# A change to a kernel

A Trainium2 kernel in raw Bass. Each change is traced through the code before it is run; then its result is given, and at the end why.

## The inputs

The reference program's inputs, by name, type and shape:

~~~text
x: float32 [32, 256, 128]
adj: float32 [32, 256, 256]
L0_gnn_w_se: float32 [3, 128]
L0_gnn_b_se: float32 [3]
L0_gnn_conv1_w: float32 [128, 128, 1]
L0_gnn_bn1_g: float32 [128]
L0_gnn_bn1_b: float32 [128]
L0_gnn_bn1_m: float32 [128]
L0_gnn_bn1_v: float32 [128]
L0_gnn_conv2_w: float32 [128, 128, 17]
L0_gnn_bn2_g: float32 [128]
L0_gnn_bn2_b: float32 [128]
L0_gnn_bn2_m: float32 [128]
L0_gnn_bn2_v: float32 [128]
L0_gnn_w_msg: float32 [128, 128]
L0_gnn_b_msg: float32 [128]
L0_gnn_w_ih: float32 [384, 256]
L0_gnn_b_ih: float32 [384]
L0_gnn_w_hh: float32 [384, 128]
L0_gnn_b_hh: float32 [384]
~~~

## The kernel

This version passes the check below. Parts that the changes do not touch are left out, as marked.

~~~python
from contextlib import ExitStack
import numpy as np
import concourse.bass as bass
from concourse import mybir
ALU = mybir.AluOpType
ACT = mybir.ActivationFunctionType
F32 = mybir.dt.float32
F32R = mybir.dt.float32r
P = 128
B = 32
N = 256
TAPS = 17
PAD = 8
EPS = 1e-5
GB = 8
NG = B // GB
C = GB * N
PH = 4
NI = N // PH
J = (N + 2 * PAD) // PH
JP = PAD // PH
CH = 512
NC = C // CH
MB = N // P
NB = CH // P
TG = TAPS // 4
SL = GB * J
QS = SL // NC
RUN = QS - 4 * JP
KIND = 16
Q = GB // 4
MW = P + 4
# ... lines 33 to 35 left out
HQ = QS // 2
# ... lines 37 to 50 left out
ISD1, ISD2, SC1, SC2, SH1, SH2, TM1, TM2, BR, BZ, BH, NSC2 = range(12)
NVEC = 12
W1, HHR, HHZ, HHN, ICR, ICZ, ICN, IMR, IMZ, IMN = range(10)
# ... lines 54 to 57 left out
def build(nc, xt_d, xn_d, adj_d, first_d, wsm_d, wcv_d, idn_d, bmsg_d, out_d):
    with ExitStack() as ctx:
        def sb(name, shape, dt=F32):
            return ctx.enter_context(nc.sbuf_tensor(name, shape, dt))
        def sem(name):
            return ctx.enter_context(nc.semaphore(name))
# ... lines 64 to 67 left out
        xn = sb("xn", [P, C // P, P])
        adj = sb("adj", [P, 2, 2, MB, N])
        H = sb("H", [P, PH, SL])
        EF = sb("EF", [P, 2, 11, QS])
# ... lines 72 to 77 left out
        w_hi, w_lo = w_hl[:, 0], w_hl[:, 1]
# ... lines 79 to 84 left out
        S = sb("S", [P, Q, MB, 4, 4])
        sq3, sq, sqn = sb("sq3", [P, MB * 4, 3]), sb("sq", [P, MB * 4, 1]), sb("sqn", [P, MB * 4, 1])
        U = sb("U", [P, 2, MB, 4, 32], F32R)
        LR = sb("LR", [P, 2, N], F32R)
# ... lines 89 to 94 left out
        A = [z[:, 0], r[:, 0], z[:, 1], r[:, 1]]
        stats = first[:, 0:96].rearrange("p (n s) -> p n s", s=6)
        mv = first[:, 96:P].rearrange("p (n s) -> p n s", s=2)
        rstd = mv[:, :, 1]
        shift = mv[:, :, 0].rearrange("p (n s) -> p n s", s=NB)
        pconst = sb("pconst", [P, 5])
        ef = EF[:, :, :, :].rearrange("p u a b -> p (u a b)")
        P1 = hn
        E_all = ef[:, 0:4 * SL].rearrange("p (c j) -> p c j", c=4)
        F_one = ef[:, 4 * SL:5 * SL]
        w_rest = ef[:, 0:(NW - NF) * P]
        taps = xn
        tapsum = [x[:, i * CH:(i + 1) * CH].rearrange("p (g o) -> p g o", g=TG) for i in range(4)]
        tapsum3 = tapsum[1]
        tapsum.append(hn[:, 0, :].rearrange("p (g o) -> p g o", g=TG))
        last_tap = z[:, 1, 0:P].rearrange("p (g o) -> p g o", g=1)
        bmsg = z[0:2, 1, P:P + MW]
        w_hhr = z[:, 1, CH - P:CH]
        bank = [ctx.enter_context(nc.psum_tensor(f"bank{i}", [P, CH], F32)) for i in range(8)]
        conv1_bank = bank[0]
        msg_bank = [bank[1], bank[7]]
        lr_bank = [bank[6], bank[5]]
        turn_bank = [bank[6], bank[6], bank[6], bank[1]]
# ... lines 118 to 123 stand in the diff
        lr_first_bank = [bank[5], bank[1]]
        msg_first_bank = [bank[i] for i in (1, 0, 2, 3, 4, 5, 1, 2)]
        x_loaded = [sem(f"x_loaded{k}") for k in range(NC)]
        xs_loaded = [sem(f"xs_loaded{s}") for s in range(2)]
        xn_loaded = [sem(f"xn_loaded{k}") for k in range(NC)]
        adj_loaded = [sem(f"adj_loaded{s}") for s in range(2)]
        out_stored = [sem(f"out_stored{k}") for k in range(NC)]
        bias_loaded, taps_loaded = sem("bias_loaded"), sem("taps_loaded")
        first_loaded, gatesw_loaded = sem("first_loaded"), sem("gatesw_loaded")
        warm_ready = sem("warm_ready")
        pconst_ready, eps_added, pool_step = sem("pconst_ready"), sem("eps_added"), sem("pool_step")
        vec_ready, setup_step = sem("vec_ready"), sem("setup_step")
        whi_ready, small_ready, gatesw_ready = sem("whi_ready"), sem("small_ready"), sem("gatesw_ready")
        tapsum_ready, cwhi_ready, cw_ready = sem("tapsum_ready"), sem("cwhi_ready"), sem("cw_ready")
        xhi_ready, x_ready = sem("xhi_ready"), sem("x_ready")
        conv1_done, h_ready = sem("conv1_done"), sem("h_ready")
        rows_step, rows_ready = sem("rows_step"), sem("rows_ready")
        lr_done, lr_ready = sem("lr_done"), sem("lr_ready")
        msg_done, msg_ready = sem("msg_done"), sem("msg_ready")
        dist_done, exp_ready, a_ready = sem("dist_done"), sem("exp_ready"), sem("a_ready")
        nmp_done, mhi_ready, m_ready = sem("nmp_done"), sem("mhi_ready"), sem("m_ready")
        d_ready, vahi_ready, va_ready = sem("d_ready"), sem("vahi_ready"), sem("va_ready")
# ... lines 146 to 154 left out
        idn4_ready, eps_ready = sem("idn4_ready"), sem("eps_ready")
# ... lines 156 to 160 left out
        gx_done, rhn_done, in_done, z_done = sem("gx_done"), sem("rhn_done"), sem("in_done"), sem("z_done")
        r_ready, hn_ready, z_ready, n_ready = sem("r_ready"), sem("hn_ready"), sem("z_ready"), sem("n_ready")
        gated_ready, narg_ready, diff_ready, f_ready = (
            sem("gated_ready"), sem("narg_ready"), sem("diff_ready"), sem("f_ready"))
        shift_ready, act_out_ready = sem("shift_ready"), sem("act_out_ready")
        turn_done, y_ready = sem("turn_done"), sem("y_ready")
        stats_ready, mv_ready, rstd_ready, out_ready = (
            sem("stats_ready"), sem("mv_ready"), sem("rstd_ready"), sem("out_ready"))
# ... lines 169 to 171 left out
        def nodes(t, b, mb):
            return t[:, b * N + mb * P:b * N + (mb + 1) * P]
        def both_blocks(bank):
            return bank[:, 0:MB * MW].rearrange("p (m c) -> p m c", m=MB)
        def part(t, s, k):
            return t[:, s, k * QS:(k + 1) * QS]
# ... lines 178 to 185 left out
        def pair_sums(t, k):
            if k < 2:
                at = k * (3 * HQ)
                return (T_hi if t is m_hi else T_lo)[:, k].rearrange("p k m -> p (k m)")[:, at:at + CH]
# ... lines 190 to 209 left out
            return ap.bitcast(F32)
        @block.sync
        def _(sp):
            def load_x(g, k):
                sp.dma_start(chunk(x, k), xt_d[g, :, k * CH:(k + 1) * CH]).then_inc(x_loaded[k], 16)
            def load_xs(g, k):
                sp.dma_start(xs[:, k % 2], xt_d[g, :, k * CH:(k + 1) * CH]).then_inc(xs_loaded[k % 2], 16)
            def load_xn(g, k):
                sp.dma_start(xn[:, NB * k:NB * k + NB, :],
                             xn_d[g, :, NB * k:NB * k + NB, :]).then_inc(xn_loaded[k], 16)
            def load_adj(g, pair):
                sp.dma_start(adj[:, pair % 2], adj_d[g, pair]).then_inc(adj_loaded[pair % 2], 16)
            def store(g, k):
                sp.wait_ge(out_ready, 4 * g + k + 1)
                sp.dma_start(out_d[g, :, NB * k:NB * k + NB, :],
                             xn[:, NB * k:NB * k + NB, :]).then_inc(out_stored[k], 16)
            def store_last(g):
                def rows(a, b):
                    return out_d[g, :, a:b, :], xn[:, a:b, :]
                sp.wait_ge(out_ready, 4 * g + 1)
                sp.dma_start(*rows(0, NB)).then_inc(out_stored[0], 16)
                for k in (1, 2):
# ... lines 232 to 241 stand in the diff
            sp.dma_start(first[:, :], first_d[:, :]).then_inc(first_loaded, 16)
            sp.dma_start(bmsg, bmsg_d[:, :]).then_inc(bias_loaded, 16)
            sp.dma_start(taps[:, :, :], wcv_d[:, 0:TAPS - 1, :]).then_inc(taps_loaded, 16)
            sp.dma_start(last_tap, wcv_d[:, TAPS - 1:TAPS, :]).then_inc(taps_loaded, 16)
            sp.dma_start(idn[:, :], idn_d[:, :]).then_inc(idn_loaded, 16)
            sp.dma_start(w_hhr, wsm_d[:, 0:P]).then_inc(hhr_loaded, 16)
            load_adj(0, 0)
            load_adj(0, 1)
            sp.wait_ge(cw_ready, 4)
            sp.wait_ge(tsum_ready, 1)
            load_x(0, 0)
            load_x(0, 2)
            load_adj_late(0, 2)
            sp.wait_ge(tw_ready, 1)
            load_x(0, 1)
            sp.wait_ge(cw_ready, 6)
            load_x(0, 3)
            sp.wait_ge(slot_diff, 4)
            sp.dma_start(w_rest, wsm_d[:, P:]).then_inc(gatesw_loaded, 16)
            load_adj_late(0, 3)
            sp.wait_ge(tw_ready, 2)
            for k in range(NC):
                load_xn(0, k)
            sp.wait_ge(msg_done, 8)
            for s in range(2):
                load_xs(1, s)
            def group(g, more):
                for s in range(2):
                    sp.wait_ge(a_ready, 8 * g + 2 * s + 6)
                    load_adj(g + 1, s)
                for k in range(NC):
                    sp.wait_ge(diff_ready, 4 * g + k + 1)
                    load_x(g + 1, k)
                    if k < 2:
                        sp.wait_ge(msg_done, 8 * g + 2 * k + 10)
                        load_xs(g + 1, k + 2)
                if more:
                    for s in range(2):
                        sp.wait_ge(msg_done, 8 * g + 2 * s + 14)
# ... lines 281 to 285 left out
                for k in range(NC):
                    sp.wait_ge(out_stored[k], 16 * g + 16)
                    load_xn(g + 1, k)
            with sp.Fori(0, NG - 2) as g:
# ... lines 290 to 292 left out
            for k in range(NC):
                sp.wait_ge(out_stored[k], 16 * NG + (16 if k == NC - 1 else 0))
        @block.tensor
        def _(pe):
            def mm(out, lhs, rhs, start=False, stop=False):
                return nc.tensor.matmul(out, lhs, rhs, start=start, stop=stop, skip_group_check=True)
            def three(out, w_h, w_l, v_h, v_l, start, stop):
                mm(out, w_h, v_h, start=start)
                mm(out, w_h, v_l)
                return mm(out, w_l, v_h, stop=stop)
# ... lines 303 to 305 left out
            def conv1(g, k):
# ... lines 307 to 309 left out
                three(conv1_bank[:, :], w_hi[:, W1, :], w_lo[:, W1, :], chunk(x_hi, k), chunk(x_lo, k),
                      True, True).then_inc(conv1_done, 1)
            def spread(bank, cols, start):
                rows = bmsg_r[:, :].rearrange("p (o d) -> p o d", o=1).broadcast_to([P, cols // MW, MW])
                return mm(bank[:, 0:cols].rearrange("p (m c) -> p m c", c=MW), ones_r[:, :], rows, start=start)
            def messages(g, b, first=False):
# ... lines 316 to 321 left out
                bank, k = msg_first_bank[b] if first else msg_bank[b % 2], b // 2
                out = both_blocks(bank)
                src = xr[:, k] if first else xs[:, k % 2]
                if first:
                    spread(bank, MB * MW, True)
# ... lines 327 to 333 left out
            def turn_rows(g, q, first=False):
# ... lines 335 to 338 left out
                for i in range(2):
                    for mb in range(MB):
                        last = nc.tensor.transpose(out[:, i * N + mb * P:i * N + (mb + 1) * P],
                                                   f32(U[:, i, mb]).rearrange("p b k -> p (b k)"), idn[:, :])
                last.then_inc(lr_done, 1)
            def distances(g, q, first=False):
# ... lines 345 to 350 left out
                for mb in range(MB):
                    for i in range(4):
                        rows = slice(32 * i, 32 * i + KIND)
                        last = mm(dist_bank[i][:, mb * N:(mb + 1) * N], LR[rows, 0, mb * P:(mb + 1) * P],
                                  LR[rows, 1, :], start=True, stop=True)
                        if mb == MB - 1:
                            last.then_inc(dist_done, 1)
            def gather(g, b, first):
# ... lines 359 to 367 left out
                for mb in range(MB):
                    last = mm(nmp_bank[:, :].rearrange("p (n b) -> p b n", b=2)[:, b % 2], msg[:, b, mb, :],
                              A[b % 4][:, mb * N:(mb + 1) * N], start=(b % 2 == 0 and mb == 0), stop=(mb == MB - 1))
                last.then_inc(nmp_done, 1)
            def third(g, i):
                n = (3, 5, 7, 8)[i]
                bank = dist_bank[(0, 1, 0, 0)[i]][:, CH // 2 * (i == 3):CH // 2 * (i == 3) + CH // 2]
# ... lines 375 to 377 left out
                for wh, wl, s in taps:
# ... lines 379 to 382 left out
                    last = three(bank, wh, wl, vh, vl, s == 0, False)
                last.then_inc(third_done, 1)
            def halves(n, extra, bank):
                slot, f = PRODUCTS[n][0:2]
                i = THIRD[slot]
                out = bank[:, :].rearrange("p (x h b) -> p h x b", h=2, b=2)
                for t in range(TG + extra):
# ... lines 390 to 393 left out
                    else:
                        at = (1 + t % 2) * HQ + 2 * m
                        vh, vl = (v[:, i, :, at:at + RUN // 2].rearrange("p k (m b) -> p k m b", b=2)
                                  for v in (T_hi, T_lo))
                    last = three(out[:, t % 2].rearrange("p (k m) b -> p k m b", k=NC), cw_hi[:, w, :], cw_lo[:, w, :],
                                 vh, vl, False, t == TG + extra - 1)
                last.then_inc(conv2_done, 1)
            def conv2(g, n, first):
# ... lines 402 to 431 left out
                for t in range(TG + extra):
# ... lines 433 to 438 left out
                    last = three(out[:, :], cw_hi[:, w, :], cw_lo[:, w, :], vh, vl, n in SHARED and t == 0,
# ... lines 440 to 497 left out
            def gates(g, k, last):
                xk, mk, ck = ((f(a, k), f(b, k)) for f, a, b in ((chunk, x_hi, x_lo), (pair_sums, m_hi, m_lo), (chunk, c_hi, c_lo)))
                def part(out, w, v, start=False, stop=False):
                    return three(out[:, :], w_hi[:, w, :], w_lo[:, w, :], v[0], v[1], start, stop)
                pe.wait_ge(x_ready, 4 * g + k + 1)
                if k >= 1:
                    pe.wait_ge(r_ready, 4 * g + k)
                part(r_bank, HHR, xk, start=True)
                if k >= 1:
                    pe.wait_ge(hn_ready, 4 * g + k)
                part(hn_bank, HHN, xk, start=True, stop=True)
                if k >= 1:
                    pe.wait_ge(z_ready, 4 * g + k)
                part(z_bank, HHZ, xk, start=True).then_inc(gx_done, 1)
# ... lines 512 to 516 left out
                part(r_bank, IMR, mk)
                if k >= 1:
                    part(r_bank, ICR, ck, stop=True).then_inc(rhn_done, 1)
                if k == NC - 1 and not last:
                    conv1(g + 1, k)
                part(z_bank, IMZ, mk)
                if k >= 1:
                    pe.wait_ge(narg_ready, 4 * g + k)
                part(in_bank, IMN, mk, start=True)
# ... lines 526 to 529 left out
                if k == 0:
                    pe.wait_ge(c_ready, 4 * g + 4)
                    part(r_bank, ICR, ck, stop=True).then_inc(rhn_done, 1)
                part(in_bank, ICN, ck, stop=True).then_inc(in_done, 1)
                if k == 0 and not last:
                    conv1(g + 1, k)
                part(z_bank, ICZ, ck, stop=True).then_inc(z_done, 1)
            def turn(g, k, last):
                pe.wait_ge(f_ready, 4 * g + k + 1)
                if k == 2 and not last:
                    pe.wait_ge(lr_ready, 2 * g + 3)
                elif k in (1, 2):
                    pe.wait_ge(y_ready, 4 * g + k)
                elif k == NC - 1 and not last:
                    pe.wait_ge(msg_ready, 8 * g + 15)
                for j in range(NB):
                    turned = nc.tensor.transpose(turn_bank[k][:, j * P:(j + 1) * P],
                                                 r[:, k % 2, j * P:(j + 1) * P], idn[:, :])
                turned.then_inc(turn_done, 1)
            def gates_final(g):
                k = NC - 1
                xk, mk, ck = ((f(a, k), f(b, k)) for f, a, b in ((chunk, x_hi, x_lo), (pair_sums, m_hi, m_lo), (chunk, c_hi, c_lo)))
                def part(out, w, v, start=False, stop=False):
                    return three(out[:, :], w_hi[:, w, :], w_lo[:, w, :], v[0], v[1], start, stop)
                pe.wait_ge(r_ready, 4 * g + k)
                part(r_bank, HHR, xk, start=True)
                part(r_bank, IMR, mk)
                pe.wait_ge(hn_ready, 4 * g + k)
                part(hn_bank, HHN, xk, start=True, stop=True)
                part(r_bank, ICR, ck, stop=True).then_inc(rhn_done, 1)
                turn(g, k - 1, True)
                pe.wait_ge(narg_ready, 4 * g + k)
# ... lines 562 to 570 stand in the diff
                pe.wait_ge(xn_loaded[k], 16 * g + 16)
                for h in range(2):
                    for j in range(2 * h, 2 * h + 2):
                        mm(turn_final_bank[j][:, j * P:(j + 1) * P], idn4[:, :], xn[:, NB * k + j, :],
                           start=(j != 1))
                for h in range(2):
                    pe.wait_ge(f_ready, 4 * g + k + 1 + h)
                    for j in range(2 * h, 2 * h + 2):
                        turned = mm(turn_final_bank[j][:, j * P:(j + 1) * P], r[:, k % 2, j * P:(j + 1) * P], idn[:, :],
                                    stop=(j != 0))
                    turned.then_inc(turn_done, 1)
            def gru_stage(g, last):
                for k in range(NC):
                    if last and k == NC - 1:
                        gates_final(g)
                        turn_final(g)
                    else:
                        gates(g, k, last)
                        if k >= 1:
                            turn(g, k - 1, last)
                    if not last:
                        messages(g + 1, 2 * k)
                        messages(g + 1, 2 * k + 1)
            def warm(out, n, blocks):
                rows = ones_r[:, :].rearrange("p (o d) -> p o d", o=1).broadcast_to([P, blocks, P])
                for _ in range(n):
                    mm(out[:, 0:blocks * P], ones_r[:, :], rows, start=True, stop=True)
# ... lines 598 to 616 left out
        def _(act):
            def v(c):
                return vec[:, c:c + 1]
# ... lines 620 to 628 left out
            def relu1(g, k, first=False):
# ... lines 630 to 632 left out
                nc.scalar.activation(dst, src, ACT.Relu, bias=v(SH1), scale=v(SC1)).then_inc(h_ready, 1)
# ... lines 634 to 638 left out
            def set_bias(g, b):
# ... lines 640 to 643 left out
                rows = bias_rows[:, :].rearrange("p (o d) -> p o d", o=1).broadcast_to([P, MB, MW])
                nc.scalar.activation(both_blocks(msg_bank[b % 2]), rows, ACT.Copy).then_inc(bias_set, 1)
# ... lines 646 to 665 left out
            def h3_hi(g, k):
                act.wait_ge(h_ready, 4 * g + k + 1)
                nc.scalar.activation(early(ec_hi, H3, 1, k)[:, 0], part(H, 3, k), ACT.Copy).then_inc(h3hi_ready, 1)
# ... lines 669 to 698 left out
            def pre(g, i):
                act.wait_ge(third_done, 4 * g - 3 + i)
                act.wait_ge(copy_ready, 6 * g + 2 * i + 2)
                src = dist_bank[i][:, 0:CH // 2].rearrange("p (x o b) -> p x o b", o=1, b=2).broadcast_to([P, CH // 4, 2, 2])
                nc.scalar.activation(shared_bank[:, :].rearrange("p (x h b) -> p x h b", h=2, b=2), src,
                                     ACT.Copy).then_inc(pre_ready, 1)
            def half(g, side, first):
                act.wait_ge(conv2_done, NP * g + SIDES[side] + 1)
                nc.scalar.activation(P1[:, side, :], side_bank[side][:, :], ACT.Identity, bias=v(SH2),
# ... lines 708 to 711 left out
            def normalise_rows(g, k):
                act.wait_ge(shift_ready, 4 * g + k + 1)
                for n in range(NB * k, NB * k + NB):
                    last = nc.scalar.activation(xn[:, n, :], xn[:, n, :], ACT.Identity,
                                                bias=shift[:, k, n - NB * k:n - NB * k + 1], scale=rstd[:, n:n + 1])
                last.then_inc(out_ready, 1)
            def mix_stage(g, first):
                if first:
                    slot_high(E1, E_all[:, 1], elow_ready, 1)
                    act.wait_ge(hhr_loaded, 16)
                    nc.scalar.activation(w_hi[:, 1, :], w_hhr, ACT.Copy).then_inc(whi_ready, 1)
                    half(g, 0, first)
# ... lines 724 to 730 left out
                    half(g, 1, first)
# ... lines 732 to 775 left out
                half(g, 0, first)
                late_hi_f(g, 2)
                pre(g, 0)
                operands(g, 1)
                half(g, 1, first)
                late_hi_f(g, 3)
                shared(g, 1, 0)
                shared(g, 1, 1)
                pre(g, 1)
                sums_hi(g, 0)
                normalise_rows(g - 1, 0)
                normalise_rows(g - 1, 1)
                weights(g, 4)
                weights(g, 5)
                weights(g, 6)
                weights(g, 7)
                sums_hi(g, 1)
                keep_thirds(g)
                relu2(g, 0)
                normalise_rows(g - 1, 2)
                normalise_rows(g - 1, 3)
                relu2(g, 1)
                sums_hi(g, 2)
                relu2(g, 2)
                sums_hi(g, 3)
# ... lines 801 to 806 stand in the diff
                    last = nc.scalar.activation(xn[:, n, :], src, ACT.Identity, bias=shift[:, k, j:j + 1],
                                                scale=rstd[:, n:n + 1])
                last.then_inc(act_out_ready, 1)
            def gru_stage(g, last):
                for k in range(NC):
                    final = last and k == NC - 1
                    if not last:
                        split_x(g + 1, k, False)
                        if k == 0:
                            set_bias(g + 1, 0)
                        set_bias(g + 1, 2 * k + 1)
                        if k == NC - 1:
                            operands(g + 1, 0)
                    act.wait_ge(rhn_done, 4 * g + k + 1)
                    nc.scalar.activation(r[:, k % 2, :], r_bank[:, :], ACT.Tanh, bias=v(BR), scale=0.5).then_inc(r_ready, 1)
                    nc.scalar.activation(hn[:, k % 2, :], hn_bank[:, :], ACT.Identity, bias=v(BH),
                                         scale=0.5).then_inc(hn_ready, 1)
                    if not last and k in (1, 2):
                        late_hi(g + 1, k - 1)
                    if not last:
                        relu1(g + 1, k)
                        h3_hi(g + 1, k)
                    if not final:
                        act.wait_ge(z_done, 4 * g + k + 1)
                        nc.scalar.activation(z[:, k % 2, :], z_bank[:, :], ACT.Tanh, bias=v(BZ),
                                             scale=0.5).then_inc(z_ready, 1)
                    act.wait_ge(narg_ready, 4 * g + k + 1)
                    nc.scalar.activation(hn[:, k % 2, :], hn[:, k % 2, :], ACT.Tanh,
                                         bias=cst[:, BIN:BIN + 1]).then_inc(n_ready, 1)
                    if not last:
                        message(g + 1, 2 * k)
                        d_hi(g + 1, k)
                        if k < NC - 1:
                            set_bias(g + 1, 2 * k + 2)
                        message(g + 1, 2 * k + 1)
# ... lines 842 to 855 stand in the diff
            act.wait_ge(first_loaded, 16)
            nc.scalar.activation(w_hi[:, 0, :], w_first, ACT.Copy).then_inc(whi_ready, 1)
            sums = cw_hi[:, TAPS:, :].rearrange("p (s g) o -> p s g o", g=TG)
            def sum_hi(s):
                nc.scalar.activation(sums[:, s], tapsum[s], ACT.Copy, scale=-1.0 if s == 2 else 1.0).then_inc(cwhi_ready, 1)
            def tap_hi(f):
                dst, src = (t[:, 0:TAPS - 1, :].rearrange("p (g k) o -> p g k o", k=4)[:, :, f] for t in (cw_hi, taps))
                nc.scalar.activation(dst, src, ACT.Copy, scale=-1.0 if f % 2 else 1.0).then_inc(cwhi_ready, 1)
            def pair_taps_hi():
                act.wait_ge(tsum_ready, 2)
                for i in (2, 3):
                    last = nc.scalar.activation(tw_hi[:, 2 * i:2 * i + 2, :], tap_pairs(i)[:, :, 0], ACT.Copy,
                                                scale=-1.0 if i % 2 else 1.0)
                last.then_inc(twhi_ready, 1)
            def gates_hi():
                act.wait_ge(gatesw_loaded, 16)
                nc.scalar.activation(w_hi[:, NF:, :], w_rest.rearrange("p (a b) -> p a b", b=P),
                                     ACT.Copy).then_inc(whi_ready, 1)
            act.wait_ge(warm_ready, 3)
            act.wait_ge(bn1_ready, 1)
            relu1(0, 0, True)
            h3_hi(0, 0)
            for k in (1, 2, 3):
# ... lines 879 to 909 left out
        def _(pool):
            def rsqrt(dst, src, eps, n):
                shape = [P, dst.shape[1]]
                nc.gpsimd.tensor_tensor(dst, src, eps.broadcast_to(shape), ALU.add).then_inc(eps_added, 1)
                pool.wait_ge(eps_added, n)
                return nc.gpsimd.tensor_tensor(dst, dst, pconst[:, 2:3].broadcast_to(shape), ALU.pow)
# ... lines 916 to 922 left out
            for c, value in enumerate((EPS, 4.0 * EPS, -0.5, 0.5, -1.0)):
                nc.gpsimd.memset(pconst[:, c:c + 1], value).then_inc(pconst_ready, 1)
            pool.wait_ge(pconst_ready, 5)
            pool.wait_ge(first_loaded, 16)
            rsqrt(pair(vec, ISD1), pair(cst, V1), pconst[:, 0:1], 1).then_inc(eps_added, 1)
            pool.wait_ge(eps_added, 2)
            step(pair(vec, SC1), pair(vec, ISD1), pair(cst, G1), ALU.mult)
            step(pair(vec, TM1), pair(vec, SC1), pair(cst, M1), ALU.mult)
            nc.gpsimd.tensor_tensor(pair(vec, SH1), pair(cst, B1), pair(vec, TM1), ALU.subtract).then_inc(bn1_ready, 1)
            pool.wait_ge(bn1_ready, 1)
            half_c = pconst[:, 3:4]
            step(pair(vec, TM1), pair(cst, BIR), pair(cst, BHR), ALU.add)
            step(pair(vec, BR), pair(vec, TM1), half_c.broadcast_to([P, 2]), ALU.mult)
            nc.gpsimd.tensor_tensor(vec[:, BH:BH + 1], cst[:, BHN:BHN + 1], half_c, ALU.mult).then_inc(vec_ready, 1)
            def chunk_rstd(g, k):
                pool.wait_ge(mv_ready, 4 * g + k + 1)
                rsqrt(rstd[:, NB * k:NB * k + NB], mv[:, NB * k:NB * k + NB, 1], pconst[:, 1:2],
                      4 * g + k + 3).then_inc(rstd_ready, 1)
            def third_rows(g, k):
                pool.wait_ge(f_step, 4 * g + k + 1)
                rows = woven(EF[:, k % 2, 6:8, :])
                even, odd = rows[:, :, :, 0], rows[:, :, :, 1]
                nxt = next_diff(k).rearrange("p a (m b) -> p a m b", b=2)
                nc.gpsimd.tensor_tensor(nxt, even[:, :, 1:], odd[:, :, 0:HQ // 2 - 1],
                                        ALU.subtract).then_inc(odd_step, 1)
                pool.wait_ge(odd_step, 4 * g + k + 1)
                nc.gpsimd.tensor_tensor(even, even, odd, ALU.subtract).then_inc(third_ready, 1)
            with pool.Fori(0, NG - 1) as g:
                for k in range(NC):
                    third_rows(g, k)
                for k in range(NC):
                    chunk_rstd(g, k)
            pool.wait_ge(bias_set, 8 * (NG - 1))
            pool.wait_ge(idn_loaded, 16)
# ... lines 957 to 965 stand in the diff
            def step(ins):
                steps[0] += 1
                ins.then_inc(setup_step, 1)
                dve.wait_ge(setup_step, steps[0])
            def v(c):
                return vec[:, c:c + 1]
            def con(c, n=P):
                return cst[0:n, c:c + 1]
            TT, TS, STT = nc.vector.tensor_tensor, nc.vector.tensor_scalar, nc.vector.scalar_tensor_tensor
            def setup_small():
                rows = H[:, :, :].rearrange("p c (k m) -> p (c k) m", k=NC)
                nc.vector.memset(f32(ones_r[:, :]), 0.0).then_inc(warm_ready, 1)
                dve.wait_ge(warm_ready, 1)
                nc.vector.memset(f32(ones_r[0:2, :]), 1.0).then_inc(warm_ready, 1)
                nc.vector.memset(rows[:, :, 0:2 * JP], 0.0)
                nc.vector.memset(rows[:, :, 2 * JP + RUN:QS], 0.0).then_inc(warm_ready, 1)
                nc.vector.memset(f32(U[:, :, :, :, :]), 0.0)
                step(nc.vector.memset(f32(bmsg_r[:, :]), 0.0))
                nc.vector.memset(f32(U[:, 0, :, :, SQH + 2:SQL + 3]), 1.0)
                step(nc.vector.memset(f32(U[:, 1, :, :, SQH:SQL + 1]), 1.0))
                dve.wait_ge(whi_ready, 1)
                TT(w_lo[:, 0, :], w_first, f32(w_hi[:, 0, :]), ALU.subtract).then_inc(small_ready, 1)
            def setup_messages():
# ... lines 989 to 991 left out
                STT(bmsg_r[0:2, :], f32(bmsg_r[0:2, :]), con(KNM, 2), bmsg, ALU.mult,
                    ALU.add).then_inc(small_ready, 1)
            def setup_bias():
                dve.wait_ge(vec_ready, 1)
                step(TS(v(NSC2), v(SC2), -1.0, None, ALU.mult))
            def setup_sum(i, a, b):
                t = taps[:, :, :].rearrange("p (g k) o -> p g k o", k=4)
                return TT(tapsum[i], t[:, :, a, :], t[:, :, b, :], ALU.add)
            def setup_hhr_lo():
                dve.wait_ge(whi_ready, 2)
                TT(w_lo[:, 1, :], w_hhr, f32(w_hi[:, 1, :]), ALU.subtract).then_inc(hhr_ready, 1)
            def setup_gates_lo():
                dve.wait_ge(whi_ready, 3)
                TT(w_lo[:, NF:, :], w_rest.rearrange("p (a b) -> p a b", b=P), f32(w_hi[:, NF:, :]),
                   ALU.subtract).then_inc(gatesw_ready, 1)
            lo_sums, hi_sums = (c[:, TAPS:, :].rearrange("p (s g) o -> p s g o", g=TG) for c in (cw_lo, cw_hi))
            def setup_sum_lo(s, n):
                dve.wait_ge(cwhi_ready, n)
                return STT(lo_sums[:, s], tapsum[s], -1.0 if s == 2 else 1.0, f32(hi_sums[:, s]), ALU.mult, ALU.subtract)
            def setup_third():
                dst = tapsum3.rearrange("p (i s) o -> p i s o", i=NTE)
                for i, s in ((0, 0), (1, 3)):
                    pairs = tapsum[s].rearrange("p (s two) o -> p s two o", two=2)
                    last = TT(dst[:, i], pairs[:, :, 0], pairs[:, :, 1], ALU.add)
# ... lines 1016 to 1019 left out
            def setup_pair_taps():
                for f in (2, 3):
                    last = TT(tap_pairs(f)[:, :, 0], tap_pairs(f)[:, :, 0], tap_pairs(f)[:, :, 1], ALU.add)
                last.then_inc(tsum_ready, 1)
            def setup_pair_taps_lo():
                dve.wait_ge(twhi_ready, 2)
                for f in (2, 3):
                    at = slice(2 * f, 2 * f + 2)
                    last = STT(tw_lo[:, at, :], tap_pairs(f)[:, :, 0], -1.0 if f % 2 else 1.0, f32(tw_hi[:, at, :]),
                               ALU.mult, ALU.subtract)
# ... lines 1030 to 1034 left out
            def setup_tap_lo(f, n):
# ... lines 1036 to 1038 left out
                return STT(dst, src, -1.0 if f % 2 else 1.0, f32(hi), ALU.mult, ALU.subtract)
# ... lines 1040 to 1043 left out
            def shifted(a, n, q):
                flat = H[:, :, :].rearrange("p a b -> p (a b)")
                at = a * SL + q * QS + 2
                return flat[:, at:at + n * SL].rearrange("p (a b) -> p a b", a=n)[:, :, 0:QS]
            def early_differences(g, k):
                dve.wait_ge(h_ready, 4 * g + k + 1)
                TT(EF[:, k % 2, 8, :], part(H, 2, k), part(H, 3, k), ALU.subtract)
                TT(EF[:, k % 2, 9, :], part(H, 3, k), shifted(0, 1, k)[:, 0], ALU.subtract).then_inc(d_ready, 1)
            def h3_lo(g, k):
                dve.wait_ge(h3hi_ready, 4 * g + k + 1)
                TT(early(ec_lo, H3, 1, k)[:, 0], part(H, 3, k), f32(early(ec_hi, H3, 1, k)[:, 0]), ALU.subtract).then_inc(h3_ready, 1)
# ... lines 1055 to 1076 left out
            def late_differences_e(g, k):
                cols = slice(k * QS, (k + 1) * QS)
# ... lines 1079 to 1090 left out
            def late_lo(g, k):
                cols = slice(k * QS, (k + 1) * QS)
# ... lines 1093 to 1102 left out
            def add_third(g, side):
# ... lines 1104 to 1108 left out
                TT(out, own, odd.broadcast_to([P, CH // 4, 2, 2]), ALU.add).then_inc(copy_ready, 1)
            def rows(g, q, first=False):
                dve.wait_ge(msg_ready, 8 * g + 4 * q + 4)
                if not first or q == 1:
                    dve.wait_ge(lr_done, 2 * g + q)
                s = S[:, q].rearrange("p m b c -> p (m b) c")[:, :, 0:3]
                s2 = s.rearrange("p e (o c) -> p e o c", o=1).broadcast_to([P, MB * 4, 2, 3])
                left, right = (U[:, i].rearrange("p m b k -> p (m b) k") for i in range(2))
                hi, lo = (left[:, :, c:c + 6].rearrange("p e (o c) -> p e o c", o=2) for c in (0, 6))
                twice = right[:, :, 0:12].rearrange("p e (o h c) -> p e o h c", o=2, h=2)
                at = 6 * g + 3 * q
                nc.vector.tensor_copy(hi, s2)
                TT(sq3[:, :, :], s, s, ALU.mult).then_inc(rows_step, 1)
                dve.wait_ge(rows_step, at + 1)
                TT(lo, s2, f32(hi), ALU.subtract)
                TS(twice[:, :, :, 0, :], f32(hi), 2.0, None, ALU.mult)
                TT(sq[:, :, :], sq3[:, :, 0:1], sq3[:, :, 1:2], ALU.add).then_inc(rows_step, 1)
                dve.wait_ge(rows_step, at + 2)
                TS(twice[:, :, :, 1, :], f32(lo), 2.0, None, ALU.mult)
                for dst in (sqn[:, :, :], left[:, :, SQH:SQH + 1], right[:, :, SQH + 2:SQH + 3]):
                    last = STT(dst, sq[:, :, :], -1.0, sq3[:, :, 2:3], ALU.mult, ALU.subtract)
                last.then_inc(rows_step, 1)
                dve.wait_ge(rows_step, at + 3)
                TT(left[:, :, SQL:SQL + 1], sqn[:, :, :], f32(left[:, :, SQH:SQH + 1]), ALU.subtract)
                TT(right[:, :, SQL + 2:SQL + 3], sqn[:, :, :], f32(right[:, :, SQH + 2:SQH + 3]),
                   ALU.subtract).then_inc(rows_ready, 1)
            def mask(g, b):
# ... lines 1136 to 1138 left out
                TT(A[b % 4], A[b % 4], adj[:, b // 2 % 2, b % 2].rearrange("p m n -> p (m n)"),
                   ALU.mult).then_inc(a_ready, 1)
# ... lines 1141 to 1144 left out
            def base(g, c, first):
                dve.wait_ge(p_ready, 2 * g + c % 2 + 1)
                TT(inner(c), grid(P1[:, c % 2, :]), phase(x[:, :], c), ALU.add).then_inc(t_step, 1)
            def conv_sum(g, c, first):
                dve.wait_ge(conv2_done, NP * g + PHASES[c] + 1)
                dve.wait_ge(t_step, 4 * g + 4)
                STT(inner(c), grid(side_bank[c % 2][:, :]), v(SC2 if c < 2 else NSC2), inner(c), ALU.mult,
                    ALU.add).then_inc(t_ready, 1)
            def conv_lo(g, c):
                dve.wait_ge(chi_ready, 4 * g + c + 1)
                STT(phase(c_lo, c), inner(c), 0.0, f32(phase(c_hi, c)), ALU.max, ALU.subtract).then_inc(c_ready, 1)
            def node_rows(k):
                return xn[:, NB * k:NB * k + NB, :]
            def residual(g, k):
                dve.wait_ge(turn_done, 4 * g + k + 1)
                dve.wait_ge(xn_loaded[k], 16 * g + 16)
                STT(node_rows(k), node_rows(k), 4.0, turn_bank[k][:, :].rearrange("p (a d) -> p a d", a=NB), ALU.mult,
                    ALU.add).then_inc(y_ready, 1)
            def norm_stats(g, k):
                dve.wait_ge(y_ready, 4 * g + k + 1)
                for j in range(NB):
                    last = nc.vector.bn_stats(stats[:, NB * k + j, :], node_rows(k)[:, j, :])
                last.then_inc(stats_ready, 1)
            def norm_mean(k):
                for j in range(NB * k, NB * k + NB):
                    last = nc.vector.bn_aggr(mv[:, j, :], stats[:, j, :])
                last.then_inc(mv_ready, 1)
            def normalise(g, k, js=range(NB)):
                dve.wait_ge(rstd_ready, 4 * g + k + 1)
                for j in js:
# ... lines 1175 to 1183 stand in the diff
                rk, zk, hk = r[:, k % 2, :], z[:, k % 2, :], hn[:, k % 2, :]
                residual(g, k - 1)
                dve.wait_ge(r_ready, 4 * g + k + 1)
                dve.wait_ge(hn_ready, 4 * g + k + 1)
                STT(hk, rk, 1.0, hk, ALU.add, ALU.mult).then_inc(gated_ready, 1)
                dve.wait_ge(gated_ready, 4 * g + k + 1)
                dve.wait_ge(in_done, 4 * g + k + 1)
                TT(hk, hk, in_bank[:, :], ALU.add).then_inc(narg_ready, 1)
                norm_shift(g, k - 2)
                norm_stats(g, k - 1)
                dve.wait_ge(n_ready, 4 * g + k + 1)
                TT(rk, chunk(x, k), hk, ALU.subtract).then_inc(diff_ready, 1)
                dve.wait_ge(stats_ready, 4 * g + k)
                norm_mean(k - 1)
                dve.wait_ge(diff_ready, 4 * g + k + 1)
                for h in range(2):
                    half = slice(h * N, (h + 1) * N)
# ... lines 1201 to 1222 stand in the diff
                        what(*args)
                def stats_done(k):
                    norm(lambda: dve.wait_ge(stats_ready, 4 * prev + k + 1))
                first = prev is None
                def late_differences(k):
                    late_differences_e(g, k)
                    late_differences_f(g, k)
                if not first:
                    rows(g, 1)
                if first:
                    rows(g, 0, first)
                    slot_low(E1, E_all[:, 1], 1)
                    setup_sum_lo(0, 4).then_inc(cw_ready, 1)
                    slot_f(0, 0)
                    rows(g, 1, first)
                    setup_third()
                    setup_hhr_lo()
                    slot_low(F0, F_one, 2)
                    slots_e_high()
                    setup_tap_lo(0, 6).then_inc(cw_ready, 1)
                    slot_f(1, 2)
                    setup_third_lo()
# ... lines 1245 to 1304 left out
                norm_mean(0)
                norm_mean(1)
# ... lines 1307 to 1311 left out
                norm_mean(2)
                norm_mean(3)
                base(g, 3, first)
                norm_shift(prev, 0)
                norm_shift(prev, 1)
                sums_lo(g, 0)
                norm_shift(prev, 2)
                norm_shift(prev, 3)
# ... lines 1320 to 1338 left out
            def gru_stage(g, last):
                for k in range(NC):
# ... lines 1341 to 1344 left out
                    if last and k == 2:
                        normalise(g, 0)
                    if not last and k == 0:
                        split_x(g + 1, 0, False)
                    if not last and k == 2:
                        rows(g + 1, 0)
                    dve.wait_ge(r_ready, 4 * g + k + 1)
                    dve.wait_ge(hn_ready, 4 * g + k + 1)
                    STT(hk, rk, 1.0, hk, ALU.add, ALU.mult).then_inc(gated_ready, 1)
# ... lines 1354 to 1360 left out
                    TT(hk, hk, in_bank[:, :], ALU.add).then_inc(narg_ready, 1)
# ... lines 1362 to 1372 left out
                    STT(rk, zk, -1.0, rk, ALU.add, ALU.mult).then_inc(f_ready, 1)
                    if last and k >= 1:
                        norm_stats(g, k - 1)
                        dve.wait_ge(stats_ready, 4 * g + k)
                        norm_mean(k - 1)
# ... lines 1378 to 1391 left out
            TT(tapsum[4], tapsum[0], tapsum[3], ALU.add).then_inc(tapsum_ready, 1)
# ... lines 1393 to 1420 left out
    return negate, np.eye(P, dtype=np.float32)
def kernel(**inputs):
# ... lines 1423 to 1427 left out
    ap = adj.reshape(B, NI, PH, NI, PH).transpose(0, 2, 1, 4, 3).reshape(B, N, N)
# ... lines 1429 to 1439 left out
    arrays = {
        "xt": xp.reshape(NG, C, P).transpose(0, 2, 1),
        "xn": xp.reshape(NG, C // P, P, P).transpose(0, 2, 1, 3),
        "adj": ap.transpose(0, 2, 1).reshape(NG, 4, 2, MB, P, N).transpose(0, 1, 4, 2, 3, 5),
# ... lines 1444 to 1455 left out
    y = res.transpose(0, 2, 1, 3).reshape(NG, NC, PH, NI, 2, P).transpose(0, 1, 4, 3, 2, 5).reshape(B, N, P)
    return np.ascontiguousarray(y)
~~~

## The check

Each version is built for the chip and then run in the instruction-level simulator with its race detector on. The run must end, and the outputs must be finite and agree with the reference within bounds. A version can fail by a data race, a semaphore race, a deadlock, NaN or inf, wrong values, a read of memory that it has not written, or a refusal by the build. The simulator fills memory that was never written with NaN and refuses most reads of bytes that still belong to an earlier tile.

## Change 1, to the kernel above

~~~diff
--- before.py
+++ after.py
@@ -118,6 +118,7 @@
         turn_final_bank = [bank[0], bank[0], bank[1], bank[7]]
         r_bank, z_bank, in_bank, hn_bank = bank[2], bank[3], bank[4], bank[5]
         dist_bank = bank[2:6]
+        z_final_bank = [bank[3], bank[2]]
         nmp_bank = bank[1]
         shared_bank, side_bank = bank[6], [bank[7], bank[0]]
         conv1_first_bank = [bank[0], bank[2], bank[3], bank[4]]
@@ -232,10 +233,11 @@
                     sp.wait_ge(act_out_ready, k)
                     sp.dma_start(*rows(NB * k, NB * k + NB)).then_inc(out_stored[k], 16)
                 k = NC - 1
+                sp.wait_ge(act_out_ready, 3)
+                sp.dma_start(*rows(NB * k, NB * k + 2)).then_inc(out_stored[k], 16)
                 sp.wait_ge(out_ready, 4 * g + 2)
-                sp.dma_start(*rows(NB * k, NB * k + 3)).then_inc(out_stored[k], 16)
-                sp.wait_ge(act_out_ready, 3)
-                sp.dma_start(*rows(NB * k + 3, NB * k + NB)).then_inc(out_stored[k], 16)
+                sp.wait_ge(act_out_ready, 4)
+                sp.dma_start(*rows(NB * k + 2, NB * k + NB)).then_inc(out_stored[k], 16)
             def load_adj_late(g, pair):
                 sp.wait_ge(a_ready, 8 * g + 2 * pair - 2)
                 load_adj(g, pair)
@@ -562,9 +564,13 @@
                 part(in_bank, IMN, mk, start=True)
                 part(in_bank, ICN, ck, stop=True).then_inc(in_done, 1)
                 pe.wait_ge(z_ready, 4 * g + k)
-                part(z_bank, HHZ, xk, start=True)
-                part(z_bank, IMZ, mk)
-                part(z_bank, ICZ, ck, stop=True).then_inc(z_done, 1)
+                pe.wait_ge(r_ready, 4 * g + k + 1)
+                for h in range(2):
+                    half = slice(h * N, (h + 1) * N)
+                    for w, v in ((HHZ, xk), (IMZ, mk), (ICZ, ck)):
+                        last = three(z_final_bank[h][:, half], w_hi[:, w, :], w_lo[:, w, :], v[0][:, half], v[1][:, half],
+                                     w == HHZ, w == ICZ)
+                    last.then_inc(z_done, 1)
             def turn_final(g):
                 k = NC - 1
                 pe.wait_ge(idn4_ready, 1)
@@ -801,6 +807,7 @@
                 relu2(g, 3)
             def normalise(g, k, js=range(NB)):
                 act.wait_ge(shift_ready, 4 * g + k)
+                k = min(k, NC - 1)
                 for j in js:
                     n = NB * k + j
                     src = turn_final_bank[j][:, j * P:(j + 1) * P] if k == NC - 1 else xn[:, n, :]
@@ -842,14 +849,15 @@
                         if k in (1, 2):
                             late_hi_f(g + 1, k - 1)
                     if final:
-                        act.wait_ge(z_done, 4 * g + k + 1)
                         for h in range(2):
                             half = slice(h * N, (h + 1) * N)
-                            nc.scalar.activation(z[:, k % 2, half], z_bank[:, half], ACT.Tanh, bias=v(BZ),
+                            act.wait_ge(z_done, 4 * g + k + 1 + h)
+                            nc.scalar.activation(z[:, k % 2, half], z_final_bank[h][:, half], ACT.Tanh, bias=v(BZ),
                                                  scale=0.5).then_inc(z_ready, 1)
                         normalise(g, 1)
                         normalise(g, 2)
-                        normalise(g, 3, (3,))
+                        normalise(g, 3, (0, 1))
+                        normalise(g, 4, (3,))
             act.dma_start(xr[:, 0], xt_d[0, :, 0:CH]).then_inc(xs_loaded[0], 16)
             rest = xr[:, 1:4, :].rearrange("p k n -> p (k n)")
             act.dma_start(rest, xt_d[0, :, CH:]).then_inc(xs_loaded[1], 16)
@@ -957,9 +965,11 @@
             nc.gpsimd.tensor_scalar(idn4[:, :], idn[:, :], 4.0, None, ALU.mult).then_inc(idn4_ready, 1)
             for k in range(NC - 1):
                 chunk_rstd(NG - 1, k)
-            pool.wait_ge(eps_ready, 1)
-            last = rstd[:, NB * (NC - 1):NB * NC]
-            nc.gpsimd.tensor_tensor(last, last, pconst[:, 2:3].broadcast_to([P, NB]), ALU.pow).then_inc(rstd_ready, 1)
+            for h in range(2):
+                pool.wait_ge(eps_ready, h + 1)
+                at = NB * (NC - 1) + 2 * h
+                last = rstd[:, at:at + 2]
+                nc.gpsimd.tensor_tensor(last, last, pconst[:, 2:3].broadcast_to([P, 2]), ALU.pow).then_inc(rstd_ready, 1)
         @block.vector
         def _(dve):
             steps = [0]
@@ -1175,9 +1185,9 @@
                     y, n = node_rows(k)[:, j, :], NB * k + j
                     last = TS(y, y, mv[:, n, 0:1], rstd[:, n:n + 1], ALU.subtract, ALU.mult)
                 last.then_inc(out_ready, 1)
-            def norm_shift(g, k, j=0):
-                at = slice(NB * k + j, NB * k + NB)
-                dve.wait_ge(rstd_ready, 4 * g + k + 1)
+            def norm_shift(g, k, a=0, b=NB, more=0):
+                at = slice(NB * k + a, NB * k + b)
+                dve.wait_ge(rstd_ready, 4 * g + k + 1 + more)
                 STT(mv[:, at, 0], mv[:, at, 0], -1.0, rstd[:, at], ALU.mult, ALU.mult).then_inc(shift_ready, 1)
             def final_chunk(g):
                 k = NC - 1
@@ -1201,22 +1211,25 @@
                     dve.wait_ge(z_ready, 4 * g + k + 1 + h)
                     STT(rk[:, half], zk[:, half], -1.0, rk[:, half], ALU.add, ALU.mult).then_inc(f_ready, 1)
                 for h in range(2):
+                    rows = range(NB * k + 2 * h, NB * k + 2 * h + 2)
                     dve.wait_ge(turn_done, 4 * g + k + 1 + h)
-                    for j in range(2 * h, 2 * h + 2):
+                    for j in (2 * h, 2 * h + 1):
                         last = nc.vector.bn_stats(stats[:, NB * k + j, :], turn_final_bank[j][:, j * P:(j + 1) * P])
-                last.then_inc(stats_ready, 1)
-                dve.wait_ge(stats_ready, 4 * g + k + 1)
-                norm_mean(k)
-                at = slice(NB * k, NB * k + NB)
-                dve.wait_ge(mv_ready, 4 * g + k + 1)
-                TS(rstd[:, at], mv[:, at, 1], 4.0 * EPS, None, ALU.add).then_inc(eps_ready, 1)
-                norm_shift(g, k - 1)
-                norm_shift(g, k, 3)
-                for j in range(3):
-                    n = NB * k + j
-                    last = TS(xn[:, n, :], turn_final_bank[j][:, j * P:(j + 1) * P], mv[:, n, 0:1], rstd[:, n:n + 1],
-                              ALU.subtract, ALU.mult)
-                last.then_inc(out_ready, 1)
+                    last.then_inc(stats_ready, 1)
+                    dve.wait_ge(stats_ready, 4 * g + k + 1 + h)
+                    for n in rows:
+                        last = nc.vector.bn_aggr(mv[:, n, :], stats[:, n, :])
+                    last.then_inc(mv_ready, 1)
+                    dve.wait_ge(mv_ready, 4 * g + k + 1 + h)
+                    at = slice(rows[0], rows[0] + 2)
+                    TS(rstd[:, at], mv[:, at, 1], 4.0 * EPS, None, ALU.add).then_inc(eps_ready, 1)
+                    if h == 0:
+                        norm_shift(g, k - 1)
+                norm_shift(g, k, 0, 2, 0)
+                norm_shift(g, k, 3, 4, 1)
+                j, n = 2, NB * k + 2
+                TS(xn[:, n, :], turn_final_bank[j][:, j * P:(j + 1) * P], mv[:, n, 0:1], rstd[:, n:n + 1],
+                   ALU.subtract, ALU.mult).then_inc(out_ready, 1)
             def mix_stage(g, prev):
                 def norm(what, *args):
                     if prev is not None:
~~~

### Trace

1. Hunks in order.
- Banks: `z_final_bank = [bank[3], bank[2]]`.
- SP `store_last`: chunk 3 is stored as rows 12-13 after `act_out_ready` 3, then rows 14-15 after `out_ready` 4g+2 and `act_out_ready` 4.
- PE `gates_final`: z is computed in two 256-column halves in banks 3 and 2, with a new wait on `r_ready` and two `z_done` increments.
- ACT `normalise`: k is clamped after the wait.
- ACT final: the `z_done` wait moves into the half loop; normalise calls are (3,(0,1)) and (4,(3,)).
- Pool: the last pow is split into two pairs on `eps_ready` 1 and 2.
- DVE: `norm_shift` takes a, b, more; the tail of `final_chunk` runs per half, and only row 14 is normalised there.

2. Values for the last group: g = 3, k = 3, so 4g = 12 and 4g+k+1 = 16. Chunk 3 holds rows 12-15.

3. Does bank 2 still hold r when z half 1 is written? `rhn_done` is raised by the ICR part, and ACT then reads `r_bank` and raises `r_ready` to 16. PE has `pe.wait_ge(r_ready, 4 * g + k + 1)` before any z matmul, so ACT's read has completed. DVE does not read bank 2 in the printed final chunk. Bank 3 still held z of chunk 2; `z_ready` 15 covers that read.

4. Can that new wait close a cycle? ACT's r tanh needs `rhn_done` 16, issued on PE earlier, before `turn(g, k - 1, True)`. ACT then does hn and waits for `narg_ready` 16. DVE's narg needs `in_done` 16, which PE raises before the new wait. DVE's `residual(g, 2)` needs `turn_done` 15, also raised earlier. No cycle.

5. Accumulation flags. For h = 0, HHZ gives start=True on bank 3 columns 0:256, IMZ gives False, and ICZ gives stop=True. For h = 1 the same happens on bank 2 columns 256:512. A start clears the bits of its whole 2 KiB bank on the touched quadrants, as the Trainium skill's PSUM page says. The halves lie in different banks, so neither start can disturb the other. ACT reads bank 3 while PE writes bank 2, so there is no bank conflict either.

6. Operand shapes: output [128, 256], moving `v[0][:, half]` [128, 256]. `chunk` is used as 2-D elsewhere. `pair_sums` for k = 3 is in left-out lines; its printed k < 2 branch is 2-D with `CH` columns. That line cannot be checked.

7. `z_done`: 15 after chunk 2, then 16 and 17, all from PE in order. ACT waits for 16 + h, reads the matching half and raises `z_ready` 16 and 17. DVE waits 16 + h and raises `f_ready` 16 and 17, which `turn_final` awaits. Both z tanh instructions precede ACT's normalise calls, and PE issues both z halves before `turn_final`, so nothing waits backwards.

8. DVE tail, h = 0: `turn_done` 16, bn_stats on rows 12 and 13 from bank 0. PE may be writing h = 1 then, into banks 1 and 7. The preloads of all four blocks were issued before the first turned matmul, and the skill's tensor engine page states that MATMULs complete in program order. Bank 0 therefore has no writer left. h = 1 waits for 17 before reading banks 1 and 7.

9. Same-engine dependencies: `stats_ready` goes from 15 to 16 and 17, with waits 16 + h before bn_aggr. `mv_ready` goes to 16 and 17, with waits 16 + h before the TS that adds eps. Each DVE read of fresh small data has a semaphore wait, which the skill's vector page says is needed despite DRAIN. Pool's `chunk_rstd` calls wait for at most `mv_ready` 15, so the extra increment cannot mislead them.

10. Pool: `rstd_ready` is 12 from the loop, 15 after chunks 0-2, then 16 for rows 12-13 and 17 for rows 14-15. The slice at = 12 + 2h has length 2, matching `[P, 2]`; all is in SBUF. Does Pool's h = 0 pow race with DVE? It touches mv elements 25 and 27. DVE at that time runs `norm_shift(g, 2)` on rows 8-11 (elements 16-23) and bn_aggr on rows 14-15 (28-31). Disjoint. Its h = 1 pow touches 29 and 31, while DVE's first chunk-3 shift touches 24-27.

11. Does `norm_shift(g, k - 1)` between the halves block? It waits for `rstd_ready` 15, which needs only `mv_ready` 15 from the earlier `norm_mean(k - 1)`. Pool does it before waiting on eps. It proceeds.

12. Shift counts: 12 from earlier groups, 13 for chunk 1, 14 for chunk 2, 15 for rows 12-13 (wait rstd 16), 16 for row 15 (wait rstd 17). ACT waits 13, 14, 15, then 16 through k = 4, which the clamp turns into chunk 3 for indexing. Without the clamp row index 19 would be out of range; `k = min(k, NC - 1)` comes after the wait and gives n = 15, `shift[:, 3, 3:4]`.

13. Row 14: its mean must stay unnegated for `ALU.subtract`. The shifts cover 12:14 and 15:16, leaving `mv[:, 14, 0:1]` intact. Its rstd is final because the preceding `norm_shift(..., 3, 4, 1)` waited for 17. Rows 12, 13 and 15 use scale times x plus shift on ACT. Each row is written once.

14. Banks during the final output: ACT reads bank 0 for rows 12-13 and bank 7 for 15, DVE reads bank 1 for 14. DVE's bn_stats on banks 0 and 7 finished before shift 15, by the `stats_ready` waits. No overlap.

15. New ACT writes to `xn` rows 12-13: PE read those rows in the preload, before `turn_done` 16; DVE waited for that before shift 15. The DMA load was awaited by PE through `xn_loaded[3]`. These accesses form a chain.

16. Stores: `act_out_ready` is 1, 2, 3 (rows 12-13), 4 (row 15). `out_ready` is 12 + 1 from `normalise(g, 0)` + 1 for row 14 = 14 = 4g+2. The second store takes rows 14-15 after both. `out_stored[3]` still receives two increments of 16, matching the final wait of 16·NG + 16.

17. Names: `rows` becomes local in `final_chunk`, which calls no `rows(...)` in its printed body. `half` on PE is a local slice next to a function called `halves`. Neither collides.

18. The riskiest access is z half 1 overwriting bank 2, closed by the new `r_ready` wait; the next is the split of shift and rstd counts, which matches number for number. The only remainder is the unseen `pair_sums` shape. The forecast is a pass.

Verdict before the run: it passes the check (chance of passing: 89 in 100).

### Result

The version passed the check.

## Why change 1 passed

A near version failed with a data race:

~~~text
PsumBankConflict: PSUM bank conflict (core 0): DVE READ(bank6) and the earlier PE WRITE(bank6) both use PSUM bank 6, partitions 0-31, and nothing orders them: the earlier instruction is PE instruction #1348 and engine DVE is only synchronized with PE instructions through #1328.
Prior Instruction I-1202 :  PE Matmult out=[dt.float32@bank6_set+256:[[512, 128], [1, 256]]] in=[dt.float32r@m_lo_set+768:[[1024, 128], [1, 256]], dt.float32r@w_hl_set+1024:[[2560, 128], [1, 128]]] start_tensor_calc=False stop_tensor_calc=False tile_size=(128, 128) tile_position=(0, 0) 
[cut]
~~~

From that version to this one:

~~~diff
--- before.py
+++ after.py
@@ -119,5 +119,5 @@
         r_bank, z_bank, in_bank, hn_bank = bank[2], bank[3], bank[4], bank[5]
         dist_bank = bank[2:6]
-        z_final_bank = [bank[3], bank[6]]
+        z_final_bank = [bank[3], bank[2]]
         nmp_bank = bank[1]
         shared_bank, side_bank = bank[6], [bank[7], bank[0]]
@@ -565,4 +565,5 @@
                 part(in_bank, ICN, ck, stop=True).then_inc(in_done, 1)
                 pe.wait_ge(z_ready, 4 * g + k)
+                pe.wait_ge(r_ready, 4 * g + k + 1)
                 for h in range(2):
                     half = slice(h * N, (h + 1) * N)
~~~

The easiest place to break is the bank that takes z half 1, `z_final_bank[1]`. PE writes it while other engines may still be reading what it held.

In the near version it was `bank[6]`, which is also `turn_bank[2]`. PE runs `turn(g, k - 1, True)` into it and DVE's `residual(g, k - 1)` reads it after `turn_done` 15. None of PE's printed waits before z half 1 follows that read. The message shows this: the PE write covers bank 6 from column 256, 256 wide, with weights at offset 1024, which is index 8, `IMZ`, and `m_lo`. So it is z half 1. The DVE read is likely `residual`'s, since the message does not name the instruction.

The passing version uses `bank[2]`, whose earlier content is r. Its only printed reader is ACT's tanh, which raises `r_ready` to 16. `pe.wait_ge(r_ready, 4 * g + k + 1)` makes PE wait for exactly that. The bank swap removes the reported pair, and the wait covers the reader that the new bank brings. Bank 2 without the wait was not run.

The rule, from the message and the Trainium skill's PSUM page, is that two engines touching one bank and quadrant must be ordered, even when only one writes.

On a chip. No chip run of this version is shown, and a pass in the simulator leaves that open.

The trace in hindsight. The forecast was right. Step 3 decided it: it named ACT's r read as the reader that bank 2 must outlast and quoted the `r_ready` wait that covers it. Step 4 rightly closed the cycle question. The recounts hold: `z_done` 16 and 17, `rstd_ready` 16 and 17, `shift_ready` 15 and 16, `out_ready` 14, and `out_stored[3]` 48 + 32 = 80 = 16·4 + 16. Step 6 left `pair_sums` for k = 3 open because its line is left out. The pass settles that it builds, and the near message shows an `m_lo` operand of 128 partitions by 256 columns for this half.

To carry over. When a change moves a PSUM output to another bank, list every engine that still reads that bank's earlier contents and find the wait on the writing engine that follows each read, whatever columns are used.
